# A change to a kernel

A Trainium2 kernel in raw Bass. Each change is traced through the code before it is run; then its result is given, and at the end why.

## The inputs

The reference program's inputs, by name, type and shape:

~~~text
x: float32 [4, 512, 512]
ctx_512: float32 [4, 512, 128]
L0_xattn_W_k: float32 [128, 128]
L0_xattn_b_k: float32 [128]
L0_xattn_ln_gamma: float32 [512]
L0_xattn_ln_beta: float32 [512]
L0_ffn_Wg: float32 [8, 512]
L0_ffn_W1: float32 [8, 352, 512]
L0_ffn_W2: float32 [8, 352, 512]
L0_ffn_W3: float32 [8, 512, 352]
~~~

## The kernel

This version passes the check below. Parts that the changes do not touch are left out, as marked.

~~~python
from contextlib import ExitStack
import numpy as np
import concourse.bass as bass
from concourse import mybir
ALU = mybir.AluOpType
ACT = mybir.ActivationFunctionType
F32, F16, BF16, I32, U32 = mybir.dt.float32, mybir.dt.float16, mybir.dt.bfloat16, mybir.dt.int32, mybir.dt.uint32
AX = mybir.AxisListType
P = 128
B, N, D = 4, 512, 512
C = 128
E, H = 8, 352
T = B * N
TPB = N // P
G = T // P
DC = D // P
HCH = [(0, 128), (128, 128), (256, 96)]
HC = len(HCH)
TOPK = 2
NT = (TOPK * T + E * (P - 1)) // P
NQ = NT + 1
ROW = D + 4
XEPS, SEPS = 1e-5, 1e-6
NTHR = T // P
W12N, W3N = DC * 2 * H, HC * D
WH = W12N // 2
# ... lines 27 to 33 left out
GROUPS = ((0, 4), (4, 4), (8, 4), (12, 4))
WARM_GATHER = 20
WARM_ROWS = 6
WARM_SLOT = 12
# ... lines 38 to 43 stand in the diff
        return
    eng.wait_ge(sem, value)
def build(nc, x, xT, ctxT, wkT, bk, gamma, beta, wgT, w12, w3, out):
    ctx = ExitStack()
    with ctx:
        def sb(name, shape, dt=F32):
            return ctx.enter_context(nc.sbuf_tensor(name, shape, dt))
        def sem(name):
            return ctx.enter_context(nc.semaphore(name))
        bank = [ctx.enter_context(nc.psum_tensor(f"bank{i}", [P, 512], F32)) for i in range(8)]
        n_table = nc.dram_tensor("n_table", [T, ROW], F32, kind="Internal").ap()
        Wp = sb("Wp", [P, (E + 1) * 2 * W12N], F16)
# ... lines 56 to 58 left out
        w3p = [stage[:, o:o + W3N].bitcast(F16) for o in (0, DC * N)]
        xT_s = [stage[:, 0:DC * N], Wp[:, 0:2 * DC * N].bitcast(F32)]
# ... lines 61 to 77 left out
        x1_s = sb("x1_s", [P, 2, D])
        n_s = sb("n_s", [P, 2, D])
        n_t = [n_s[:, 0, :], n_s[:, 1, :], x1_s[:, 0, :], x1_s[:, 1, :]]
        nT_s = sb("nT_s", [P, 2, D])
        junk = sb("junk", [P, D])
        ident = sb("ident", [P, P])
        below = sb("below", [P, P], F16)
        ones16 = sb("ones16", [P, P], F16)
        iota = sb("iota", [P, P])
        thr = sb("thr", [P, NTHR])
# ... lines 88 to 94 stand in the diff
        spare_p = sb("spare_p", [1, 16])
        ones = sb("ones", [P, P])
        guard = sb("guard", [P, E])
        up_s = sb("up_s", [P, 3])
# ... lines 99 to 101 left out
        wsum = sb("wsum", [P, E])
        wrs = sb("wrs", [P, E])
# ... lines 104 to 114 left out
        zero8 = sb("zero8", [P, E])
# ... lines 116 to 122 left out
        lmin = sb("lmin", [P, 2])
        esum = sb("esum", [P, 2])
        einv = sb("einv", [P, 2])
# ... lines 126 to 131 stand in the diff
        dlt = sb("dlt", [P, G])
        edl = sb("edl", [P, G])
        wden = sb("wden", [P, G])
        wrow = sb("wrow", [P, G, 4])
        oh = sb("oh", [P, G, TOPK, E], F16)
        cnt = sb("cnt", [P, E])
        cmp_n = sb("cmp_n", [P, E, NTHR])
        ntile = sb("ntile", [P, E])
        tend = sb("tend", [P, E])
        start = sb("start", [P, E])
        pick = sb("pick", [P, TPB * TOPK, E])
        eoff = sb("eoff", [P, TPB, E], F16)
        emask = sb("emask", [P, E])
        ecode = sb("ecode", [P, E])
        epart = sb("epart", [P, E])
        espread = sb("espread", [P, E])
        jcol = sb("jcol", [P, 1])
        csum = sb("csum", [P, len(GROUPS), E], F16)
        qstart = sb("qstart", [P, 1])
        sel = sb("sel", [P, NQ], F16)
        tabT = sb("tabT", [P, P], F16)
        posi = sb("posi", [P, G * TOPK], I32)
        qi = sb("qi", [P, G * TOPK], I32)
        ri = sb("ri", [P, G * TOPK], I32)
        qf = sb("qf", [P, G * TOPK], F16)
        rf = sb("rf", [P, G * TOPK], F16)
        steps8 = sb("steps8", [P, P, TPB * TOPK], F16)
        tok16 = sb("tok16", [P, G, TOPK], F16)
        tfree = sb("tfree", [P, 2 * NQ])
        gidx = sb("gidx", [P, NQ], U32)
        sidx = sb("sidx", [P, NQ], U32)
        ecol = sb("ecol", [P, NQ])
        ecoli = sb("ecoli", [P, NQ], I32)
# ... lines 165 to 170 stand in the diff
        ng = [ng_s[:, k, :] for k in range(3)]
        nTm = [v[:, :].bitcast(F16) for v in (kvg_s, kv_s)]
        act_a = [L_s[:, k, 0:H] for k in range(2)]
        hid = [x1_s[:, k, 0:H] for k in range(2)]
        hT = [n_s[:, k, 0:HC * P].bitcast(F16).rearrange("p (k c m) -> p k (c m)", k=2, m=P) for k in range(2)]
# ... lines 176 to 180 left out
        s_const = sem("s_const")
        s_key = sem("s_key")
        s_gam = sem("s_gam")
        s_cin = sem("s_cin")
        s_zst = sem("s_zst")
        s_xT = [sem(f"s_xT{b}") for b in range(B)]
        s_ctx = [sem(f"s_ctx{b}") for b in range(B)]
        s_xl = [sem(f"s_xl{g}") for g in range(G)]
        s_w = [sem(f"s_wl{i}") for i in range(E)]
        s_w3 = [sem(f"s_w3_{i}") for i in range(E)]
        s_wg, s_wq, s_wqp, s_wmax, s_wrs, s_wsc, s_wrec, s_winv = [
            sem(n) for n in ("s_wg", "s_wq", "s_wqp", "s_wmax", "s_wrs", "s_wsc", "s_wrec", "s_winv")]
        s_hi, s_lo = sem("s_hi"), sem("s_lo")
        s_w3q, s_w3qp, s_w3s, s_w3r, s_w3sc, s_w3rec, s_yinv, s_yt = [
            sem(n) for n in ("s_w3q", "s_w3qp", "s_w3s", "s_w3r", "s_w3sc", "s_w3rec", "s_yinv", "s_yt")]
        s_w3h, s_w3l = sem("s_w3h"), sem("s_w3l")
        s_stn = [sem(f"s_stn{i}") for i in range(4)]
        s_wst = sem("s_wst")
        s_zr = sem("s_zr")
        s_ups = sem("s_ups")
        s_ngam = sem("s_ngam")
        s_kvp, s_kv, s_kneg, s_kvc, s_kvjp, s_kvj = [sem(n) for n in ("s_kvp", "s_kv", "s_kneg", "s_kvc", "s_kvjp", "s_kvj")]
        s_Gp, s_G, s_op, s_o, s_ogp, s_prod, s_mp, s_msq, s_kvg = [
            sem(n) for n in ("s_Gp", "s_G", "s_op", "s_o", "s_ogp", "s_prod", "s_mp", "s_msq", "s_kvg")]
        s_dl, s_ed, s_wd, s_w1, s_w2, s_wi = [sem(n) for n in ("s_dl", "s_ed", "s_wd", "s_w1", "s_w2", "s_wi")]
        s_bn, s_mv, s_va, s_al, s_S, s_T, s_L, s_E, s_ei, s_x1 = [
            sem(n) for n in ("s_bn", "s_mv", "s_va", "s_al", "s_S", "s_T", "s_L", "s_E", "s_ei", "s_x1")]
        s_xn, s_sq, s_vr, s_rs, s_n, s_nTp, s_nT, s_scp, s_top, s_ti = [
            sem(n) for n in ("s_xn", "s_sq", "s_vr", "s_rs", "s_n", "s_nTp", "s_nT", "s_scp", "s_top", "s_ti")]
        s_r = sem("s_r")
        s_oh, s_cs, s_rank, s_cntp, s_pick, s_pos, s_rq, s_rqf, s_ohp, s_ohr, s_ohc, s_tab, s_sel, s_tabT, s_gp, s_et, s_eoff, s_esp, s_jcol = [
# ... lines 212 to 223 stand in the diff
            if all(isinstance(v, int) for _, v in waits):
                return
            if eng is nc.vector or eng.engine == nc.vector.engine:
                eng.memset(spare_v[:, site:site + 1], 0.0)
            else:
                eng.tensor_tensor(spare_p[0:1, site:site + 1], half[0:1, :], half[0:1, :], ALU.add)
# ... lines 230 to 235 left out
        def real(b):
            return 0 <= b < B
        def body_slots(b):
            return [(b - 1, TPB - 1)] + [(b, i) for i in range(TPB - 1)]
        def batches(slot):
            for b in range(B + 2):
# ... lines 242 to 247 left out
        def ring_free(eng, q):
            eng.wait_ge(s_eoff, 3)
            eng.wait_ge(s_op, B - 1)
            wait(eng, s_tab, min(q - 1, 2))
# ... lines 252 to 255 left out
        def _(eng):
# ... lines 257 to 274 left out
            def slot(b, i):
# ... lines 276 to 282 left out
                if i == 2 and real(b + 2) and b >= 0:
                    eng.wait_ge(s_op, b + 1)
                    eng.dma_start(xT_s[b % 2], xT[bass.ds(b + 2, 1)].rearrange("a p n -> p (a n)")).then_inc(s_xT[b + 2], 16)
# ... lines 286 to 288 left out
                if real(b1):
# ... lines 290 to 293 left out
                    eng.dma_start(nrows[bass.ds(g, 1), :, 0:D].rearrange("a p d -> (a p) d"), n_t[g % 4]).then_inc(s_stn[g % 4], 16)
            def router_store(b):
                eng.wait_ge(s_w2, b + 1)
                eng.wait_ge(s_wi, len(GROUPS) if b == B - 1 else b + 1)
                eng.dma_start(nrows[bass.ds(b * TPB, TPB), :, D:ROW].rearrange("g p k -> p g k"),
# ... lines 299 to 302 left out
            router_store(B - 1)
            eng.wait_ge(s_sct, 16 * NT)
        @block.gpsimd
        def _(eng):
            eng.memset(ident[:, :], 0.0).then_inc(s_const, 1)
# ... lines 308 to 317 stand in the diff
                              pattern=[[1, P]], channel_multiplier=-1).then_inc(s_const, 1)
            eng.memset(ones16[:, :], 1.0).then_inc(s_const, 1)
            eng.memset(zero8[:, :], 0.0).then_inc(s_const, 1)
            for dst, step, n, first, mul in ((iota, 1, P, 0, 0), (thr, P, NTHR, 0, 0), (tok1, P, G, 1, 1), (dump1, 0, 1, T + 1, 1),
                                             (ecode, NTHR, E, 0, 0), (epart, 0, E, 0, 1)):
# ... lines 323 to 332 stand in the diff
                g, k = g_of(b, i), i % 2
                eng.wait_ge(s_va, g + 1)
                wait(eng, s_T, g - 1)
                eng.tensor_tensor(alpha[:, k:k + 1], va[:, k:k + 1], half[:, :], ALU.pow).then_inc(s_al, 1)
# ... lines 337 to 351 stand in the diff
                eng.tensor_scalar(winv[:, :], wrec[:, :], up_s[:, 2:3], None, ALU.mult).then_inc(s_winv, 1)
            def router_weights(b):
                cols = bass.ds(b * TPB, TPB)
                eng.wait_ge(s_ed, b + 1)
                eng.tensor_tensor(wden[:, cols], edl[:, cols], ones[:, 0:TPB], ALU.add).then_inc(s_wd, 1)
                eng.wait_ge(s_wd, b + 1)
                w1 = wrow[:, cols, 0:1].rearrange("p g a -> p (g a)")
                w2 = wrow[:, cols, 1:2].rearrange("p g a -> p (g a)")
                wait(eng, s_w1, b)
                eng.tensor_tensor(w1, wden[:, cols], minus1[:, 0:TPB], ALU.pow).then_inc(s_w1, 1)
                eng.wait_ge(s_w1, b + 1)
                wait(eng, s_w2, b)
                eng.tensor_tensor(w2, edl[:, cols], w1, ALU.mult).then_inc(s_w2, 1)
            def gamma_keys(b):
# ... lines 366 to 368 left out
                eng.tensor_tensor(kvg_s[:, :], kv_s[:, :], gam_s[:, :], ALU.mult).then_inc(s_kvg, 1)
            def slot(b, i):
                bn_, in_ = lead(b, i)
                b1, i1 = lag(b, i, 1)
# ... lines 373 to 398 stand in the diff
            batches(slot)
            router_weights(B - 1)
            eng.wait_ge(s_idx, 1)
            for i in range(4):
                eng.wait_ge(s_stn[i], 16 * G // 4)
            eng.wait_ge(s_wst, 16 * B)
# ... lines 405 to 415 left out
            for g in range(G):
# ... lines 417 to 428 left out
        def _(eng):
# ... lines 430 to 463 left out
            def slot(b, i):
# ... lines 465 to 474 left out
                if real(b):
# ... lines 476 to 478 left out
                    eng.activation(L_s[:, k, :], L_s[:, k, :], ACT.Exp, scale=-1.0, bias=lmin[:, k:k + 1],
                                   accum_out=esum[:, k:k + 1]).then_inc(s_E, 1)
                if i == 2 and real(b + 1):
# ... lines 482 to 484 left out
                if real(bn_) and i < TPB - 1:
                    scaled(bn_, in_)
                b1, i1 = lag(b, i, 1)
                if real(b1) and i > 0:
                    row_squares(b1, i1)
                if real(b) and i == TPB - 1:
                    row_squares(b, i)
                if real(bn_) and i == TPB - 1:
                    scaled(bn_, in_)
                if i == 3 and real(b + 2):
                    kv_evac(b + 2)
                if i == 0 and real(b + 1):
# ... lines 497 to 502 stand in the diff
                eng.wait_ge(s_w3[e], 16)
                wait(eng, s_w3q, k)
                eng.activation(w3junk, W3[:, e * W3N:(e + 1) * W3N], ACT.Square, accum_out=w3sq[:, e:e + 1]).then_inc(s_w3q, 1)
# ... lines 506 to 512 stand in the diff
                eng.wait_ge(s_wsc, 1)
                wait(eng, s_lo, 2 * k - 1)
                eng.activation(Wp[:, 2 * k * W12N + h * WH:2 * k * W12N + (h + 1) * WH], wst[k][:, h * WH:(h + 1) * WH],
                               ACT.Copy, scale=wscale[:, k:k + 1]).then_inc(s_hi, 1)
            def weight_loads(n):
                if n in W12_LOAD_SLOT:
                    e = 1 + W12_LOAD_SLOT.index(n)
                    eng.dma_start(wst[e], w12[e]).then_inc(s_w[e], 16)
                if n in W3_LOAD_SLOT:
                    e = W3_ORDER[W3_LOAD_SLOT.index(n)]
                    if e < TPB:
                        for g in range(e * W3N // D, (e + 1) * W3N // D):
                            eng.wait_ge(s_xl[g], 32)
                        eng.wait_ge(s_n, (e + 1) * W3N // D)
                    eng.dma_start(W3[:, e * W3N:(e + 1) * W3N], w3[e]).then_inc(s_w3[e], 16)
            eng.wait_ge(s_key, 16 * 3)
            kv_evac(0)
            kvj_evac(0)
# ... lines 531 to 544 stand in the diff
                    eng.activation(w3p[t % 2][:, c * D:(c + 1) * D], W3[:, bass.ds(e * W3N + c * D, D)], ACT.Copy,
                                   scale=w3sc[:, bass.ds(e, 1)]).then_inc(s_w3h, 1)
            def tile(t):
                r, e = t % 2, None
                if t < NT:
# ... lines 550 to 552 left out
                    eng.activation(act_a[r], bank[r][:, 0:H], ACT.Silu, scale=winv[:, bass.ds(e, 1)]).then_inc(s_a, 1)
                if t > 0:
                    eng.wait_ge(s_hTp, t)
                    wait(eng, s_yp, t - 2)
                    eng.activation(hTf[1 - r] if t <= PLAIN else hT[1 - r][:, 0, :], bank[6][:, 0:HC * P], ACT.Copy).then_inc(s_hT, 1)
# ... lines 558 to 588 left out
        def _(eng):
# ... lines 590 to 617 left out
            def classes(q):
# ... lines 619 to 623 left out
                eng.tensor_tensor(oh[:, g0:g0 + m, :, :], wrow[:, g0:g0 + m, 2:4, None].to_broadcast([P, m, TOPK, E]),
                                  iota[:, None, None, 0:E].to_broadcast([P, m, TOPK, E]), ALU.is_equal).then_inc(s_oh, 1)
            def class_sums(q):
                g0, m = GROUPS[q]
                eng.wait_ge(s_oh, q + 1)
                with nc.allow_low_precision(reason="whole numbers up to 32"):
                    eng.tensor_reduce(csum[:, q, :], oh[:, 0:g0 + m, :, :].rearrange("p g k e -> p e (g k)"), AX.X, ALU.add).then_inc(s_cs, 1)
            def router(b):
                cols = bass.ds(b * TPB, TPB)
                eng.wait_ge(s_ti, TPB * (b + 1) + 1)
                eng.tensor_tensor(dlt[:, cols], top[:, :, 1],
                                  top[:, :, 0], ALU.subtract).then_inc(s_dl, 1)
            def places(q):
                g0, m = GROUPS[q]
                cols = slice(g0 * TOPK, (g0 + m) * TOPK)
                eng.wait_ge(s_rank, q + 1)
                wait(eng, s_pos, q)
                eng.tensor_tensor(pick[:, 0:m * TOPK, :].rearrange("p (g k) e -> p g k e", k=TOPK), oh[:, g0:g0 + m, :, :],
                                  bank[0][:, 0:m * E].rearrange("p (g e) -> p g e", e=E)[:, :, None, :].to_broadcast([P, m, TOPK, E]),
                                  ALU.mult).then_inc(s_pick, 1)
                eng.wait_ge(s_pick, q + 1)
                with nc.allow_low_precision(reason="whole numbers up to 16384"):
                    eng.tensor_reduce(posi[:, cols], pick[:, 0:m * TOPK, :], AX.X, ALU.add).then_inc(s_pos, 1)
# ... lines 647 to 656 stand in the diff
                ring_free(eng, q)
                cols, ring = slice(g0 * TOPK, (g0 + m) * TOPK), slice(i0, i0 + m * TOPK)
                shape = [P, P, m * TOPK]
                eng.wait_ge(s_rqf, 2 * q + 1)
                eng.tensor_tensor(oh_r[:, a, :, ring], steps8[:, :, ring], rf[:, None, cols].to_broadcast(shape), ALU.is_equal).then_inc(s_ohp, 1)
                eng.wait_ge(s_rqf, 2 * q + 2)
                eng.tensor_tensor(oh_c[:, a, :, ring], steps8[:, :, ring], qf[:, None, cols].to_broadcast(shape), ALU.is_equal).then_inc(s_ohc, 1)
# ... lines 664 to 669 stand in the diff
            def diagonal(k):
                eng.wait_ge(s_wg, k + 1)
                eng.tensor_tensor_reduce(diag[:, :], bank[5][:, P:2 * P], ident[:, :], 1.0, 0.0, ALU.mult, ALU.add,
                                         wsq[:, k:k + 1]).then_inc(s_wq, 1)
            def new_row(b, i):
# ... lines 675 to 678 left out
                eng.scalar_tensor_tensor(x_s[g], L_s[:, k, :], einv[:, k:k + 1], x_s[g], ALU.mult, ALU.add).then_inc(s_x1, 1)
# ... lines 680 to 690 left out
            def w12_low(k, h):
# ... lines 692 to 695 left out
                cols = slice(h * WH, (h + 1) * WH)
# ... lines 697 to 700 left out
            def slot(b, i):
# ... lines 702 to 724 left out
                if i == TPB - 1 and real(bn_):
# ... lines 726 to 728 left out
                if real(b3):
                    g = g_of(b3, i3)
                    choices(b3, i3)
                    for q, (g0, m) in enumerate(GROUPS):
                        if g == g0 + m - 1:
                            classes(q)
                            if q + 1 < len(GROUPS):
# ... lines 736 to 738 left out
                if n == 2 * E:
                    weight_sums()
                if i == 0 and 1 < b < B:
# ... lines 742 to 754 stand in the diff
            eng.wait_ge(s_esp, 1)
            eng.tensor_tensor_reduce(espread[:, :], espread[:, :], emask[:, :], 1.0, 0.0, ALU.mult, ALU.add, jcol[:, :]).then_inc(s_jcol, 1)
            centre_keys(0)
            eng.wait_ge(s_gam, 16 * 2)
# ... lines 759 to 790 stand in the diff
                eng.tensor_tensor(w3sum[:, :], bank[6][:, HC * P:HC * P + E], guard[:, :], ALU.max).then_inc(s_w3s, 1)
            def raw_scale():
                eng.wait_ge(s_winv, 2)
                eng.scalar_tensor_tensor(yraw[:, :], winv[:, :], 2.0 ** 43, winv[:, :], ALU.mult, ALU.mult).then_inc(s_yraw, 1)
            def w3_scale():
                eng.wait_ge(s_w3r, 1)
                eng.tensor_scalar(w3sc[:, :], w3rs[:, :], WSCALE, None, ALU.mult).then_inc(s_w3sc, 1)
                eng.reciprocal(w3rec[:, :], w3rs[:, :]).then_inc(s_w3rec, 1)
                eng.wait_ge(s_w3rec, 1)
                eng.scalar_tensor_tensor(yinv[:, :], yraw[:, :], 2.0 ** -15, w3rec[:, :], ALU.mult, ALU.mult).then_inc(s_yinv, 1)
            def w3_low(t, e, c):
# ... lines 802 to 804 left out
                eng.wait_ge(s_w3h, HC * (t - PLAIN) + c + 1)
                eng.scalar_tensor_tensor(w3p[r][:, W3N + c * D:W3N + (c + 1) * D], W3[:, bass.ds(e * W3N + c * D, D)],
                                         w3sc[:, bass.ds(e, 1)], w3p[r][:, c * D:(c + 1) * D], ALU.mult, ALU.subtract).then_inc(s_w3l, 1)
# ... lines 808 to 814 stand in the diff
                if t < NT:
                    e = eng.value_load(ecoli[0:1, t:t + 1], min_val=0, max_val=E - 1)
                    eng.wait_ge(s_ng[t % 3], 16 * (t // 3 + 1))
# ... lines 818 to 821 left out
                    eng.tensor_scalar(wsel[:, :], ng[t % 3][:, D + 2:D + 4], ecol[:, t:t + 1], (yraw if t < PLAIN else yinv)[:, bass.ds(e, 1)],
                                      ALU.is_equal, ALU.mult).then_inc(s_ws, 1)
                    eng.wait_ge(s_ws, t + 1)
                    wait(eng, s_y, t - 1)
                    eng.tensor_tensor_reduce(wmul[:, :], wsel[:, :], ng[t % 3][:, D:D + 2], 1.0, 0.0, ALU.mult, ALU.add,
                                             wm[:, r:r + 1]).then_inc(s_wm, 1)
                if t > PLAIN:
                    eng.wait_ge(s_hT, t)
                    eng.tensor_tensor(hT[1 - r][:, 1, :], bank[6][:, 0:HC * P], hT[1 - r][:, 0, :], ALU.subtract).then_inc(s_hl, 1)
                if t < NT:
# ... lines 832 to 837 left out
                    eng.scalar_tensor_tensor(hid[r], bank[2 + r][:, 0:H], winvh[:, bass.ds(e, 1)], act_a[r], ALU.mult, ALU.mult).then_inc(s_h, 1)
# ... lines 839 to 857 left out
        def _(eng):
            tabled = []
            def warm(moving, times, home=5):
# ... lines 861 to 866 stand in the diff
                eng.wait_ge(s_oh, q + 1)
                wait(eng, s_cs, q)
                eng.wait_ge(s_kv, B)
                if q > 0:
                    eng.wait_ge(s_prod, B)
                    eng.wait_ge(s_pick, q)
                eng.matmul(bank[0][:, 0:m * E], ones16[:, :], eoff[:, 0:m, :].rearrange("p a e -> p (a e)"), start=True, stop=False)
                for a in range(m):
                    if q > 0:
                        eng.matmul(bank[0][:, a * E:(a + 1) * E], ones16[:, :], csum[:, q - 1, :], start=False, stop=False,
                                   skip_group_check=True)
                    for k in range(TOPK):
                        if a > 0:
                            eng.matmul(bank[0][:, a * E:m * E], ones16[:, :], oh[:, g0:g0 + m - a, k, :], start=False, stop=False,
                                       skip_group_check=True)
                for k in range(TOPK):
                    mm = eng.matmul(bank[0][:, 0:m * E], below[:, :], oh[:, g0:g0 + m, k, :], start=False, stop=(k == TOPK - 1))
                mm.then_inc(s_rank, 1)
            def counts():
                eng.wait_ge(s_wmax, 1)
                eng.wait_ge(s_cs, len(GROUPS) - 1)
                eng.wait_ge(s_oh, len(GROUPS))
                eng.matmul(bank[1][:, 0:E], ones16[:, :], csum[:, len(GROUPS) - 2, :], start=True, stop=False)
                for g in range(G - TPB, G):
                    for k in range(TOPK):
                        mm = eng.matmul(bank[1][:, 0:E], ones16[:, :], oh[:, g, k, :], start=False, stop=(g == G - 1 and k == TOPK - 1))
                mm.then_inc(s_cntp, 1)
            def table(q):
                g0, m = GROUPS[q]
                i0, a = g0 % TPB * TOPK, g0 // TPB % 2
                eng.wait_ge(s_ohc, q + 1)
# ... lines 898 to 905 stand in the diff
                if b > 0:
                    eng.wait_ge(s_ctx[b], 16)
                eng.matmul(bank[0][:, :], wk_s[:, :], ctx_s[:, bass.ds(b * N, N)], start=True, stop=True).then_inc(s_kvp, 1)
            def turn_keys(b):
                eng.wait_ge(s_kvc, b + 1)
                wait(eng, s_msq, b)
                for c in range(TPB):
                    mm = eng.transpose(bank[1][:, c * C:(c + 1) * C], kv_s[:, c * P:(c + 1) * P], ident[:, :])
                mm.then_inc(s_kvjp, 1)
            def gram(b):
                if b == B - 1:
# ... lines 917 to 919 left out
                for c in range(TPB):
                    mm = eng.matmul(bank[0][:, 0:C], kvj_s[:, c, :], kvj_s[:, c, :], start=(c == 0), stop=(c == TPB - 1))
                mm.then_inc(s_Gp, 1)
            def outs(b, half_):
# ... lines 924 to 926 left out
                for c in range(2 * half_, 2 * half_ + 2):
                    mm = eng.matmul(bank[1][:, :], kvj_s[:, c, :], xT_s[b % 2][:, c * N:(c + 1) * N], start=(c == 0), stop=(c == DC - 1))
# ... lines 929 to 934 left out
            def squares(b):
                eng.wait_ge(s_prod, b + 1)
                for i in range(TPB):
                    mm = eng.matmul(bank[1][:, i:i + 1], prod_s[:, i * P:(i + 1) * P], ones[:, 0:1], start=True, stop=True)
# ... lines 939 to 945 left out
            def turn_n(b, i):
                if real(b):
# ... lines 948 to 950 left out
                    for c in range(DC):
                        mm = eng.transpose(bank[6][:, c * P:(c + 1) * P], n_t[g % 4][:, c * P:(c + 1) * P], ident[:, :])
                    mm.then_inc(s_nTp, 1)
            def weight_norms(n):
                eng.wait_ge(s_msq, B)
                eng.wait_ge(s_wq, E)
                eng.matmul(bank[1][:, E:2 * E], ones[:, :], wsq[:, :], start=True, stop=True).then_inc(s_wqp, 1)
            def weight_gram(k, first, last):
                eng.wait_ge(s_w[k], 16)
                wait(eng, s_wq, k)
                for c in range(first, last):
                    w_ = upper[k][:, c * P:(c + 1) * P]
                    mm = eng.matmul(bank[5][:, P:2 * P], w_, w_, start=(c == 0), stop=(c == W12N // P - 1))
                if last == W12N // P:
                    mm.then_inc(s_wg, 1)
            def router(b, i):
# ... lines 967 to 970 left out
                else:
                    eng.wait_ge(s_T, G)
                for c in range(DC):
                    mm = eng.matmul(score_bank(g)[:, 0:E], nT_s[:, i % 2, c * P:(c + 1) * P], wg_s[:, c, :], start=(c == 0), stop=(c == DC - 1))
                mm.then_inc(s_scp, 1)
# ... lines 976 to 996 stand in the diff
                    drain(n)
                    return
                b3, i3 = lag(b, i, 4)
                if real(b3):
# ... lines 1001 to 1003 left out
                if i == 2 and real(b + 1):
                    outs(b + 1, 1)
                if i == 0 and b > 1:
                    rank(b - 2)
                ba, ia = lead(b, i, 2)
                if real(ba) and i != 2:
                    sims(ba, ia)
                if i == 3 and real(b + 1):
                    squares(b + 1)
                if i == 3 and real(b + 2):
                    keys(b + 2)
                if i == 0 and real(b + 1):
                    turn_keys(b + 1)
                if n > GRAM_SLOTS[E - 1][-1]:
                    if n == 2 * E - 1:
                        eng.wait_ge(s_wq, E)
# ... lines 1020 to 1032 stand in the diff
                if i == 2 and real(b + 1):
                    gram_outs(b + 1)
                    sims(ba, ia)
            eng.wait_ge(s_const, NCONST)
            warm(ones16[:, :], WARM_START)
            eng.wait_ge(s_key, 16 * 3)
            keys(0)
            warm(ones16[:, :], 2 * WARM_SLOT)
            turn_keys(0)
            warm(ones16[:, :], WARM_SLOT)
# ... lines 1043 to 1051 left out
            eng.matmul(bank[6][:, 0:NQ], tabT[:, :], sel[:, :], start=True, stop=True).then_inc(s_gp, 1)
            warm(oh[:, :, :, :].rearrange("p g k e -> p (g k e)"), WARM_GATHER, 7)
            def turn_rows(t):
                if t < NT:
                    eng.wait_ge(s_ng[t % 3], 16 * (t // 3 + 1))
                    wait(eng, s_ml, t)
                    for c in range(DC):
                        mm = eng.transpose(bank[5][:, c * P:(c + 1) * P], ng[t % 3][:, c * P:(c + 1) * P], ident[:, :])
                    mm.then_inc(s_mTp, 1)
            def up(e, which, r):
                for c in range(DC):
                    n_high, n_low = [nTm[r][:, k * D + c * P:k * D + (c + 1) * P] for k in range(2)]
                    w_high, w_low = [Wp[:, bass.ds(e * (2 * W12N) + (k * W12N + (2 * c + which) * H), H)] for k in range(2)]
                    for k, (n_, w_) in enumerate(((n_high, w_high), (n_high, w_low), (n_low, w_high))):
                        mm = eng.matmul(bank[2 * which + r][:, 0:H], n_, w_, start=(c == 0 and k == 0),
                                        stop=(c == DC - 1 and k == 2))
                return mm
            def down(t, e):
                r = t % 2
                if t < PLAIN:
                    eng.wait_ge(s_hT, t + 1)
                    wait(eng, s_y, t - 1)
                    for c, (h0, n) in enumerate(HCH):
                        mm = eng.matmul(ybank(t)[:, :], hTf[r][0:n, c * P:(c + 1) * P], W3[0:n, bass.ds(e * W3N + c * D, D)], start=(c == 0),
# ... lines 1076 to 1080 left out
                for c, (h0, n) in enumerate(HCH):
                    h_high, h_low = [hT[r][0:n, k, c * P:(c + 1) * P] for k in range(2)]
                    w_high, w_low = [w3p[r][0:n, k * W3N + c * D:k * W3N + (c + 1) * D] for k in range(2)]
                    for k, (h_, w_) in enumerate(((h_high, w_high), (h_low, w_high), (h_high, w_low))):
                        mm = eng.matmul(ybank(t)[:, :], h_, w_, start=(c == 0 and k == 0), stop=(c == HC - 1 and k == 2))
                return mm
            def tile(t, before):
# ... lines 1088 to 1097 left out
                if t > 0:
# ... lines 1099 to 1103 left out
                    for c, (h0, n) in enumerate(HCH):
                        mm = eng.transpose(bank[6][0:n, c * P:(c + 1) * P], hid[1 - r][:, h0:h0 + n], ident[:, :])
                    if t == PLAIN - 1:
                        eng.wait_ge(s_w3q, E)
                        mm = eng.matmul(bank[6][:, HC * P:HC * P + E], ones[:, :], w3sq[:, :], start=True, stop=True,
                                        skip_group_check=True)
# ... lines 1110 to 1153 left out
~~~

## The check

Each version is built for the chip and then run in the instruction-level simulator with its race detector on. The run must end, and the outputs must be finite and agree with the reference within bounds. A version can fail by a data race, a semaphore race, a deadlock, NaN or inf, wrong values, a read of memory that it has not written, or a refusal by the build. The simulator fills memory that was never written with NaN and refuses most reads of bytes that still belong to an earlier tile.

## Change 1, to the kernel above

~~~diff
--- before.py
+++ after.py
@@ -38,6 +38,7 @@
 GRAM_SLOTS = ((1,), (2,), (3, 4), (5, 6), (7, 8), (9, 10), (11, 12), (13, 14))
 WARM_START = 48
 NSCALE = 2.0 ** 10
+ROOT_D = D ** 0.5
 WSCALE = 2.0 ** 15
 def wait(eng, sem, value):
     if isinstance(value, int) and value <= 0:
@@ -88,7 +89,6 @@
         tok1 = sb("tok1", [P, G])
         dump1 = sb("dump1", [P, 1])
         half = sb("half", [P, 1])
-        inv_d = sb("inv_d", [P, 1])
         eps_x = sb("eps_x", [P, 1])
         spare_v = sb("spare_v", [1, 16])
         spare_a = sb("spare_a", [P, 2])
@@ -126,6 +126,9 @@
         xneg = sb("xneg", [P, 4])
         ssq = sb("ssq", [P, 2])
         vr = sb("vr", [P, 2])
+        iota16 = sb("iota16", [P, P], F16)
+        colr = sb("colr", [P, TPB * TOPK])
+        colq = sb("colq", [P, TPB * TOPK])
         rstd = sb("rstd", [P, 2])
         top = sb("top", [P, TPB, 8])
         topi = sb("topi", [P, TPB, 8], U32)
@@ -165,6 +168,8 @@
         COLS = TPB * TOPK
         oh_r = xT_s[0][:, 0:P * COLS].bitcast(F16).rearrange("p (a r c) -> p a r c", r=P, c=COLS)
         oh_c = xT_s[0][:, P * COLS:2 * P * COLS].bitcast(F16).rearrange("p (a r c) -> p a r c", r=P, c=COLS)
+        last_r = xT_s[0][:, P * COLS // 2:P * COLS].bitcast(F16).rearrange("p (c r) -> p c r", r=P)
+        last_q = xT_s[0][:, P * COLS + P * COLS // 2:2 * P * COLS].bitcast(F16).rearrange("p (c r) -> p c r", r=P)
         cmp_t = beta_s[:, 0:NQ * E].rearrange("p (t e) -> p t e", e=E)
         zrow = prod_s
         w3junk = nT_s[:, :, :].rearrange("p a n -> p (a n)")[:, 0:W3N // 2].bitcast(BF16)
@@ -212,12 +217,13 @@
             sem(n) for n in ("s_oh", "s_cs", "s_rank", "s_cntp", "s_pick", "s_pos", "s_rq", "s_rqf", "s_ohp", "s_ohr", "s_ohc", "s_tab",
                              "s_sel", "s_tabT", "s_gp", "s_et", "s_eoff", "s_esp", "s_jcol")]
         s_idx = sem("s_idx")
+        s_i16, s_col = sem("s_i16"), sem("s_col")
         s_ng = [sem(f"s_ng{i}") for i in range(3)]
         s_mTp, s_mT, s_ml, s_ap, s_a, s_bp, s_h, s_hTp, s_hT, s_hl, s_yp, s_y, s_ws, s_wm = [
             sem(n) for n in ("s_mTp", "s_mT", "s_ml", "s_ap", "s_a", "s_bp", "s_h", "s_hTp", "s_hT", "s_hl", "s_yp", "s_y", "s_ws", "s_wm")]
         s_sct = sem("s_sct")
         s_yraw = sem("s_yraw")
-        NCONST = 20
+        NCONST = 19
         def hold(eng, site, *waits):
             for s, v in waits:
                 wait(eng, s, v)
@@ -308,10 +314,9 @@
             eng.memset(below[:, :], 1.0).then_inc(s_const, 1)
             eng.memset(ones[:, :], 1.0).then_inc(s_const, 1)
             eng.memset(half[:, :], -0.5).then_inc(s_const, 1)
-            eng.memset(inv_d[:, :], 1.0 / D).then_inc(s_const, 1)
-            eng.memset(eps_x[:, :], XEPS).then_inc(s_const, 1)
+            eng.memset(eps_x[:, :], D * XEPS).then_inc(s_const, 1)
             eng.memset(guard[:, :], 1e-30).then_inc(s_const, 1)
-            eng.wait_ge(s_const, 7)
+            eng.wait_ge(s_const, 6)
             eng.affine_select(out=ident[:, :], in_=ident[:, :], compare_op=ALU.not_equal, fill=1.0, base=0,
                               pattern=[[-1, P]], channel_multiplier=1).then_inc(s_const, 1)
             eng.affine_select(out=below[:, :], in_=below[:, :], compare_op=ALU.is_gt, fill=0.0, base=0,
@@ -323,10 +328,10 @@
                 eng.iota(dst[:, :], [[step, n]], base=first, channel_multiplier=mul,
                          allow_small_or_imprecise_dtypes=True).then_inc(s_const, 1)
             eng.memset(emask[:, :], 1.0).then_inc(s_const, 1)
-            eng.wait_ge(s_const, 18)
+            eng.wait_ge(s_const, 17)
             eng.affine_select(out=emask[:, :], in_=emask[:, :], compare_op=ALU.is_ge, fill=0.0, base=0,
                               pattern=[[-NTHR, E]], channel_multiplier=1).then_inc(s_const, 1)
-            eng.wait_ge(s_const, 19)
+            eng.wait_ge(s_const, 18)
             eng.affine_select(out=emask[:, :], in_=emask[:, :], compare_op=ALU.is_ge, fill=0.0, base=NTHR - 1,
                               pattern=[[NTHR, E]], channel_multiplier=-1).then_inc(s_const, 1)
             def scale(b, i):
@@ -337,15 +342,18 @@
             def norm(b, i):
                 g, k = g_of(b, i), i % 2
                 eng.wait_ge(s_sq, g + 1)
-                eng.tensor_scalar(vr[:, k:k + 1], ssq[:, k:k + 1], inv_d[:, 0:1], eps_x[:, 0:1], ALU.mult, ALU.add).then_inc(s_vr, 1)
+                eng.tensor_tensor(vr[:, k:k + 1], ssq[:, k:k + 1], eps_x[:, :], ALU.add).then_inc(s_vr, 1)
                 eng.wait_ge(s_vr, g + 1)
                 wait(eng, s_n, g - 1)
                 eng.tensor_tensor(rstd[:, k:k + 1], vr[:, k:k + 1], half[:, :], ALU.pow).then_inc(s_rs, 1)
                 hold(eng, 0, (s_rs, g + 1), (s_stn[g % 4], 16 * (g // 4)), (s_nTp, g - 3))
                 eng.tensor_scalar(n_t[g % 4], x_s[g], xneg[:, g % 4:g % 4 + 1], rstd[:, k:k + 1], ALU.add, ALU.mult).then_inc(s_n, 1)
             def weight_scale():
+                eng.wait_ge(s_wmax, 1)
+                eng.tensor_tensor(wrs[:, :], wsum[:, :], half[:, 0:1].to_broadcast([P, E]), ALU.pow).then_inc(s_wrs, 1)
                 eng.wait_ge(s_wrs, 1)
                 eng.tensor_scalar(wscale[:, :], wrs[:, :], up_s[:, 0:1], None, ALU.mult).then_inc(s_wsc, 1)
+            def weight_inverse():
                 eng.tensor_scalar(winvh[:, :], wrs[:, :], up_s[:, 1:2], None, ALU.mult).then_inc(s_winv, 1)
                 eng.tensor_tensor(wrec[:, :], wsum[:, :], wrs[:, :], ALU.mult).then_inc(s_wrec, 1)
                 eng.wait_ge(s_wrec, 1)
@@ -373,26 +381,25 @@
                 if real(bn_) and i in (1, 2):
                     scale(bn_, in_)
                 n = TPB * (b + 1) + i - (TPB - 1)
+                if i == 2 and real(b - 2) and b < B:
+                    router_weights(b - 2)
                 if real(b1):
                     norm(b1, i1)
                 if real(bn_) and i in (0, 3):
                     scale(bn_, in_)
-                if i == 2 and real(b - 2) and b < B:
-                    router_weights(b - 2)
                 if n == 2 * E + 1:
-                    eng.wait_ge(s_wmax, 1)
-                    eng.tensor_tensor(wrs[:, :], wsum[:, :], half[:, 0:1].to_broadcast([P, E]), ALU.pow).then_inc(s_wrs, 1)
                     weight_scale()
                     router_weights(2)
+                    weight_inverse()
                 if i == 1 and real(b + 1):
                     gamma_keys(b + 1)
-                if n == 17:
+                if n == 13:
                     eng.wait_ge(s_mp, B)
                     eng.memset(zrow[:, :], 0.0).then_inc(s_zr, 1)
             for k, v in enumerate((WSCALE, 2.0 ** 7 / (WSCALE * NSCALE), 1.0 / (WSCALE * NSCALE))):
                 eng.memset(up_s[:, k:k + 1], v).then_inc(s_ups, 1)
             eng.memset(minus1[:, :], -1.0).then_inc(s_ups, 1)
-            eng.wait_ge(s_const, 20)
+            eng.wait_ge(s_const, NCONST)
             eng.memset(thr[:, 0:1], -1.0).then_inc(s_ups, 1)
             gamma_keys(0)
             eng.wait_ge(s_ups, 5)
@@ -497,6 +504,7 @@
                     kvj_evac(b + 1)
                 if n == 20:
                     w12_high(0, 0)
+                    router_exp(B - 1)
                     w12_high(0, 1)
             def w3_square(k):
                 e = W3_ORDER[k]
@@ -506,7 +514,7 @@
             def router_exp(b):
                 eng.wait_ge(s_dl, b + 1)
                 cols = bass.ds(b * TPB, TPB)
-                eng.activation(edl[:, cols], dlt[:, cols], ACT.Exp).then_inc(s_ed, 1)
+                eng.activation(edl[:, cols], dlt[:, cols], ACT.Exp, scale=ROOT_D).then_inc(s_ed, 1)
             def w12_high(k, h):
                 if k >= E:
                     return
@@ -531,14 +539,13 @@
             gram_copy(0)
             o_evac(0)
             batches(slot)
-            router_exp(B - 1)
             eng.wait_ge(s_tab, len(GROUPS))
             eng.activation(tabT[:, :], bank[5][:, 0:P], ACT.Copy).then_inc(s_tabT, 1)
             def mT_evac(t):
                 if t < NT:
                     eng.wait_ge(s_mTp, t + 1)
                     wait(eng, s_bp, t - 1)
-                    eng.activation(nTm[t % 2][:, 0:D], bank[5][:, :], ACT.Copy, scale=NSCALE).then_inc(s_mT, 1)
+                    eng.activation(nTm[t % 2][:, 0:D], bank[5][:, :], ACT.Copy, scale=NSCALE * ROOT_D).then_inc(s_mT, 1)
             def w3_high(t, e, c):
                 if PLAIN <= t < NT:
                     wait(eng, s_yp, t - 1)
@@ -647,10 +654,11 @@
                 eng.wait_ge(s_pos, q + 1)
                 eng.tensor_scalar(ri[:, cols], posi[:, cols], P - 1, None, ALU.bitwise_and).then_inc(s_rq, 1)
                 eng.tensor_scalar(qi[:, cols], posi[:, cols], 7, None, ALU.arith_shift_right).then_inc(s_rq, 1)
+                row, col = (colr[:, :], colq[:, :]) if q == len(GROUPS) - 1 else (rf[:, cols], qf[:, cols])
                 eng.wait_ge(s_rq, 2 * q + 1)
-                eng.tensor_copy(rf[:, cols], ri[:, cols]).then_inc(s_rqf, 1)
+                eng.tensor_copy(row, ri[:, cols]).then_inc(s_rqf, 1)
                 eng.wait_ge(s_rq, 2 * q + 2)
-                eng.tensor_copy(qf[:, cols], qi[:, cols]).then_inc(s_rqf, 1)
+                eng.tensor_copy(col, qi[:, cols]).then_inc(s_rqf, 1)
             def columns(q):
                 g0, m = GROUPS[q]
                 i0, a = g0 % TPB * TOPK, g0 // TPB % 2
@@ -664,6 +672,10 @@
                 eng.wait_ge(s_ohp, q + 1)
                 eng.tensor_tensor(oh_r[:, a, :, ring], oh_r[:, a, :, ring],
                                   tok16[:, g0:g0 + m, :].rearrange("p g k -> p (g k)")[:, None, :].to_broadcast(shape), ALU.mult).then_inc(s_ohr, 1)
+            def last_column(c):
+                g = G - TPB + c // TOPK
+                eng.tensor_scalar(last_r[:, c, :], iota16[:, :], colr[:, c:c + 1], tok1[:, g:g + 1], ALU.is_equal, ALU.mult).then_inc(s_col, 1)
+                eng.tensor_scalar(last_q[:, c, :], iota16[:, :], colq[:, c:c + 1], None, ALU.is_equal).then_inc(s_col, 1)
             def weight_sums():
                 eng.wait_ge(s_wqp, 1)
                 eng.tensor_tensor(wsum[:, :], bank[1][:, E:2 * E], guard[:, :], ALU.max).then_inc(s_wmax, 1)
@@ -742,13 +754,14 @@
                     places(b - 2)
                 if n == 18:
                     places(2)
-                if n in (11, 14, 19):
-                    columns((n - 11) // 3 if n < 18 else 2)
+                if n in (11, 16, 18):
+                    columns((11, 16, 18).index(n))
             eng.memset(spare_v[:, 12:13], 0.0).then_inc(s_scp, 1)
             eng.memset(spare_v[:, 13:14], 0.0).then_inc(s_scp, 1)
             eng.memset(spare_v[:, 15:16], 0.0).then_inc(s_ti, 1)
             eng.wait_ge(s_const, NCONST)
             eng.tensor_copy(steps8[:, :, :], iota[:, :, None].to_broadcast([P, P, TPB * TOPK])).then_inc(s_eoff, 1)
+            eng.tensor_copy(iota16[:, :], iota[:, :]).then_inc(s_i16, 1)
             eng.tensor_copy(tok16[:, :, :], tok1[:, :, None].to_broadcast([P, G, TOPK])).then_inc(s_eoff, 1)
             eng.tensor_copy(eoff[:, :, :], ecode[:, None, :].to_broadcast([P, TPB, E])).then_inc(s_eoff, 1)
             eng.tensor_tensor(espread[:, :], epart[:, :], ecode[:, :], ALU.subtract).then_inc(s_esp, 1)
@@ -759,32 +772,45 @@
             eng.tensor_scalar(gam_s[:, :], gam_s[:, :], -1.0, None, ALU.mult).then_inc(s_ngam, 1)
             eng.tensor_scalar(beta_s[:, :], beta_s[:, :], -1.0, None, ALU.mult).then_inc(s_ngam, 1)
             batches(slot)
-            steps = [0]
-            def then(ins):
-                steps[0] += 1
-                ins.then_inc(s_r, 1)
-                eng.wait_ge(s_r, steps[0])
             last = len(GROUPS) - 1
+            places(last)
+            eng.wait_ge(s_i16, 1)
+            ring_free(eng, last)
+            eng.wait_ge(s_rqf, 2 * last + 2)
+            last_column(0)
             eng.wait_ge(s_ups, 5)
             eng.wait_ge(s_cntp, 1)
-            then(eng.tensor_tensor(cmp_n[:, :, :], bank[1][:, 0:E, None].to_broadcast([P, E, NTHR]),
-                                   thr[:, None, :].to_broadcast([P, E, NTHR]), ALU.is_gt))
-            then(eng.tensor_reduce(ntile[:, :], cmp_n[:, :, :], AX.X, ALU.add))
-            then(eng.tensor_tensor_scan(tend[:, :], ntile[:, :], zero8[:, :], 0.0, ALU.add, ALU.add))
-            then(eng.tensor_tensor(start[:, :], tend[:, :], ntile[:, :], ALU.subtract))
+            eng.tensor_tensor(cmp_n[:, :, :], bank[1][:, 0:E, None].to_broadcast([P, E, NTHR]),
+                              thr[:, None, :].to_broadcast([P, E, NTHR]), ALU.is_gt).then_inc(s_r, 1)
+            last_column(1)
+            eng.wait_ge(s_r, 1)
+            eng.tensor_reduce(ntile[:, :], cmp_n[:, :, :], AX.X, ALU.add).then_inc(s_r, 1)
+            last_column(2)
+            eng.wait_ge(s_r, 2)
+            eng.tensor_tensor_scan(tend[:, :], ntile[:, :], zero8[:, :], 0.0, ALU.add, ALU.add).then_inc(s_r, 1)
+            last_column(3)
+            eng.wait_ge(s_r, 3)
+            eng.tensor_tensor(start[:, :], tend[:, :], ntile[:, :], ALU.subtract).then_inc(s_r, 1)
+            last_column(4)
+            eng.wait_ge(s_r, 4)
             eng.wait_ge(s_jcol, 1)
-            then(eng.tensor_tensor_reduce(espread[:, :], start[:, :], emask[:, :], 1.0, 0.0, ALU.mult, ALU.add, qstart[:, :]))
+            eng.tensor_tensor_reduce(espread[:, :], start[:, :], emask[:, :], 1.0, 0.0, ALU.mult, ALU.add, qstart[:, :]).then_inc(s_r, 1)
+            for c in range(5, TPB * TOPK):
+                last_column(c)
+            eng.wait_ge(s_r, 5)
             eng.tensor_scalar(sel[:, :], iota[:, 0:NQ], jcol[:, 0:1], qstart[:, 0:1], ALU.subtract, ALU.is_equal).then_inc(s_sel, 1)
-            places(last)
-            columns(last)
+            eng.tensor_tensor(cmp_t, iota[:, 0:NQ, None].to_broadcast([P, NQ, E]),
+                              tend[:, None, :].to_broadcast([P, NQ, E]), ALU.is_ge).then_inc(s_r, 1)
             eng.wait_ge(s_gp, 1)
             eng.tensor_scalar(gidx[:, :], bank[6][:, 0:NQ], -1.0, 0.0, ALU.add, ALU.max).then_inc(s_idx, 1)
-            then(eng.tensor_scalar(tfree[:, 0:NQ], bank[6][:, 0:NQ], 0.0, dump1[:, 0:1], ALU.is_equal, ALU.mult))
+            eng.tensor_scalar(tfree[:, 0:NQ], bank[6][:, 0:NQ], 0.0, dump1[:, 0:1], ALU.is_equal, ALU.mult).then_inc(s_r, 1)
+            eng.wait_ge(s_r, 6)
+            eng.tensor_reduce(ecol[:, :], cmp_t, AX.X, ALU.add).then_inc(s_r, 1)
+            eng.wait_ge(s_r, 7)
             eng.scalar_tensor_tensor(sidx[:, :], bank[6][:, 0:NQ], -1.0, tfree[:, 0:NQ], ALU.add, ALU.add).then_inc(s_idx, 1)
-            then(eng.tensor_tensor(cmp_t, iota[:, 0:NQ, None].to_broadcast([P, NQ, E]),
-                                   tend[:, None, :].to_broadcast([P, NQ, E]), ALU.is_ge))
-            then(eng.tensor_reduce(ecol[:, :], cmp_t, AX.X, ALU.add))
-            then(eng.tensor_scalar(ecol[:, :], ecol[:, :], float(E - 1), None, ALU.min))
+            eng.wait_ge(s_r, 8)
+            eng.tensor_scalar(ecol[:, :], ecol[:, :], float(E - 1), None, ALU.min).then_inc(s_r, 1)
+            eng.wait_ge(s_r, 9)
             eng.tensor_copy(ecoli[:, :], ecol[:, :]).then_inc(s_et, 1)
             def w3_sums():
                 eng.wait_ge(s_hTp, PLAIN - 1)
@@ -808,7 +834,7 @@
             def low_rows(t):
                 if t < NT:
                     eng.wait_ge(s_mT, t + 1)
-                    eng.scalar_tensor_tensor(nTm[t % 2][:, D:2 * D], bank[5][:, :], NSCALE, nTm[t % 2][:, 0:D], ALU.mult,
+                    eng.scalar_tensor_tensor(nTm[t % 2][:, D:2 * D], bank[5][:, :], NSCALE * ROOT_D, nTm[t % 2][:, 0:D], ALU.mult,
                                              ALU.subtract).then_inc(s_ml, 1)
             def tile(t):
                 r = t % 2
@@ -861,6 +887,9 @@
                 for _ in range(times):
                     eng.matmul(bank[home][:, P:P + moving.shape[-1]], ones16[:, :], moving, start=home != 5 or not tabled, stop=True,
                                skip_group_check=True)
+            def warm_beside(times):
+                for _ in range(times):
+                    eng.matmul(bank[5][:, 2 * P:3 * P], ones16[:, :], ones16[:, :], start=False, stop=True, skip_group_check=True)
             def rank(q):
                 g0, m = GROUPS[q]
                 eng.wait_ge(s_eoff, 3)
@@ -898,8 +927,16 @@
                 eng.wait_ge(s_ohr, q + 1)
                 for c in range(m * TOPK):
                     mm = eng.matmul(bank[5][:, 0:P], oh_c[:, a, :, i0 + c], oh_r[:, a, :, i0 + c], start=(q == 0 and c == 0),
-                                    stop=(q == len(GROUPS) - 1 and c == m * TOPK - 1), skip_group_check=True)
+                                    stop=False, skip_group_check=True)
                 tabled.append(q)
+                mm.then_inc(s_tab, 1)
+            def last_table():
+                for c in range(TPB * TOPK):
+                    eng.wait_ge(s_col, 2 * (c + 1))
+                    mm = eng.matmul(bank[5][:, 0:P], last_q[:, c, :], last_r[:, c, :], start=False, stop=(c == TPB * TOPK - 1),
+                                    skip_group_check=True)
+                    if c < TPB * TOPK - 1:
+                        warm(ones16[:, :], 2)
                 mm.then_inc(s_tab, 1)
             def keys(b):
                 wait(eng, s_prod, b)
@@ -976,21 +1013,23 @@
             def drain(n):
                 if n == 17:
                     router(B - 1, 0)
+                    warm(ones16[:, :], WARM_SLOT)
                     turn_n(B - 1, 2)
                     router(B - 1, 1)
                 if n == 18:
+                    rank(2)
+                    warm(ones16[:, :], WARM_SLOT // 2)
                     turn_n(B - 1, 3)
-                    rank(2)
                     router(B - 1, 2)
+                    warm(ones16[:, :], WARM_SLOT // 2)
                 if n == 19:
                     router(B - 1, 3)
                 if n == 20:
-                    warm(ones16[:, :], WARM_SLOT)
+                    table(1)
+                    rank(3)
                     counts()
-                    rank(3)
                     table(2)
-                    warm(ones16[:, :], 3 * WARM_SLOT)
-                    table(3)
+                    last_table()
             def slot(b, i):
                 n = TPB * (b + 1) + i - (TPB - 1)
                 if b >= B:
@@ -1020,13 +1059,15 @@
                     warm(ones16[:, :], WARM_SLOT)
                 for k, slots in enumerate(GRAM_SLOTS):
                     if n in slots:
+                        if k == E - 1 and n == slots[-1]:
+                            warm_beside(WARM_SLOT // 2)
                         h, part = slots.index(n), W12N // P // len(slots)
                         weight_gram(k, h * part, (h + 1) * part)
+                        if k == E - 1 and n != slots[-1]:
+                            warm_beside(WARM_SLOT // 2)
                 turn_n(*lag(b, i, 2))
                 if n == 15:
-                    eng.wait_ge(s_wq, E)
                     table(0)
-                    table(1)
                 if i == 1 and real(b + 1):
                     gram(b + 1)
                     outs(b + 1, 0)
~~~

### Trace

1. Hunks in order.
   - `ROOT_D` is added. `inv_d` goes. `iota16` (256 B per partition), `colr` and `colq` (32 B each) come.
   - `last_r` and `last_q` are views on `xT_s[0]`. `s_i16` and `s_col` are new. `NCONST` goes 20 to 19.
   - GpSimd: `eps_x = D*XEPS`, constant waits 7/18/19 to 6/17/18, `norm` by an add, `weight_scale` split, `router_weights` moved, `zrow` memset at n=13.
   - ScalarE: `router_exp(B - 1)` at n=20, scales by `ROOT_D`.
   - VectorE: group 3 goes through `last_column`. `columns` runs at 11, 16, 18. The tail gets explicit `s_r` waits.
   - TensorE: `warm_beside`, `last_table`, reordered drains, `table(1)` at n=20, one `s_wq` wait removed.

2. Constants. ident, below, ones, half, eps_x, guard make 6, which matches the wait. Two selects give 8, ones16 and zero8 give 10, six iotas 16, emask 17. The select after the wait for 17 gives 18, and the last gives 19 = `NCONST`. The counts agree.

3. Scaling. `rstd` becomes (ssq + D·eps)^-0.5, which is the old value divided by sqrt(D). Scores shrink by the same factor, ranking is unchanged, and `scale=ROOT_D` in `router_exp` restores the difference. `mT_evac` and `low_rows` both use `NSCALE * ROOT_D`, so high and low halves match the old size. `eps_x[:, :]` is [P,1], as are `vr` and `ssq` slices. Values are preserved.

4. Views. `oh_r` is f32 columns 0:1024 as (a=2, r=128, c=8). `last_r` is 512:1024, exactly a=1, with 1024 f16. `last_q` is 1536:2048, exactly a=1 of `oh_c`. Can `last_column(0)` overwrite group 1 before `table(1)` has read it? `ring_free(eng, last)` waits `s_tab >= min(2, 2)`, which means tables 0 and 1 completed. TensorE matmuls complete in program order, so 2 names table(1). The same wait orders VectorE's own earlier writes there, since table(1) waited on `s_ohc` and `s_ohr`.

5. Operands of `last_column`. `iota16` is written under `s_i16`, waited before use. `colr` and `colq` are covered by `s_rqf >= 8`. For c=0, g=12; for c=7, g=15, the same (g k) order as `cols`. Token numbers reach 2048, exact in f16. Pointer scalars `colr` and `tok1` are both F32, and so share one dtype, as VectorE needs for two scalars in one instruction.

6. `last_table` waits 2, 4, ..., 16 on `s_col`; each column gives two increments from VectorE alone. `stop=False` in `table` only moves the end to the last matmul. `s_tab` reaches 4 once; ScalarE's `wait_ge(s_tab, len(GROUPS))` then reads bank 5, and no warm matmul follows the last one inside `last_table`. The interleaved `warm` calls write columns P:2P with `start=False`, because `tabled` is no longer empty. So the table bits survive.

7. Is bank 5 exposed by the removed `eng.wait_ge(s_wq, E)` before `table(0)`? VectorE's `diagonal(7)` reads bank 5. At n=15 the kept lines are `if n == 2 * E - 1: eng.wait_ge(s_wq, E)`, and 2·8−1 = 15, earlier in the same slot. The removed wait was a duplicate.

8. `warm_beside` at n=13 stands after the first half of `weight_gram(7)`, which waited `s_wq >= 7`; at n=14 it stands before the second half, and `diagonal(7)` cannot start before `s_wg >= 8`. No reader is in bank 5. The Trainium skill's PSUM page says a matmul without first_mm overwrites where the bit is clear and clears nothing. The c=0 start cleared the bank, so columns 2P:3P are overwritten, then accumulated, and the gram in P:2P is intact.

9. Table order. `columns(0)` at 11 follows `places(0)` at n=9; `columns(1)` at 16 follows `places(1)` at n=13; at n=18 `places(2)` precedes `columns(2)`, whose `ring_free` needs `s_tab >= 1`, from TensorE's n=15. Does the move of `table(1)` to n=20 block VectorE? Only `ring_free(last)` needs 2, after `places(last)`. TensorE issues table(1), rank(3), counts, table(2), last_table. Table(1) needs columns(1), rank(3) needs `s_pick >= 3` from `places(2)`, and table(2) needs columns(2). All are inside VectorE's batches. No cycle in the printed order.

10. `rank(2)` now precedes `turn_n(B-1, 3)`. It needs `s_oh >= 3`, from row 11, whose score was issued by `lag(b, i, 4)` at n=16. The VectorE slot of `choices` for row 11 is left out; nothing printed makes it depend on row 15's transpose.

11. `counts` against `places(last)`: banks 1 and 0 differ. `rank(3)` rewrites bank 0 only after `s_pick >= 3`. `cmp_n` reads bank 1 after `s_cntp`.

12. Tail counts: cmp_n 1, ntile 2, tend 3, start 4, qstart 5, cmp_t 6, tfree 7, ecol 8, min 9. Reads: ntile after 1, scan after 2, start after 3, espread after 4 and `s_jcol`, sel after 5, `cmp_t` reads `tend` after 3, the reduce after 6, sidx after 7, min after 8, `ecoli` after 9. Each same-engine read has its wait. VectorE is FIFO, and the increments come in order. `cmp_t` sits on `beta_s` (320 columns) and is now written before `s_gp`; the readers of beta are left out, but `s_cntp` already implies that all 16 rows were classified.

13. GpSimd. `weight_scale` still waits `s_wmax`, then `s_wrs`, and `weight_inverse` waits `s_wrec`. The `zrow` memset overlays `prod_s`, read last by `squares(3)` at TensorE n=12; `wait_ge(s_mp, B)` covers it, and the slot 13 wait looks back only one slot. `router_weights(b - 2)` before `norm` waits `s_ed`; the ScalarE slot of that exp is left out, two batches back in data.

14. ScalarE n=20: `router_exp(B - 1)` sits between the halves of `w12_high(0, ...)`. A cycle would need VectorE to wait for `s_hi` 2 before `router(B - 1)`. That placement is left out, so this is only residual risk. `weight_inverse` after `router_weights(2)` has no printed consumer before the tail.

15. Weighing. No printed line yields a fault. The riskiest new access is `last_column` writing over the a=1 ring, closed by `ring_free(eng, last)` with `s_tab >= 2`. The second is bank 5 at n=15, closed by the kept `s_wq` wait. The remaining doubt is a deadlock through unprinted slot orders in steps 10, 13 and 14. The forecast is a pass.

Verdict before the run: it passes the check (chance of passing: 82 in 100).

### Result

The version passed the check. It also gave the right result on a Trainium2 chip.

## Why change 1 passed

A near version failed with a data race:

~~~text
PsumBankConflict: PSUM bank conflict (core 0): DVE READ(bank7) and the earlier PE WRITE(bank7) both use PSUM bank 7, partitions 0-31, and nothing orders them: the earlier instruction is PE instruction #429 and engine DVE is only synchronized with PE instructions through #409.
Prior Instruction I-6222 :  PE Matmult out=[dt.float32@bank7_set+128:[[512, 128], [1, 128]]] in=[dt.float16@ones16_set:[[128, 128], [1, 128]], dt.float16@ones16_set:[[128, 128], [1, 128]]] start_tensor_calc=True stop_tensor_calc=True tile_size=(128, 128) tile_position=(0, 0) 
[cut]
~~~

From that version to this one:

~~~diff
--- before.py
+++ after.py
@@ -888,4 +888,7 @@
                     eng.matmul(bank[home][:, P:P + moving.shape[-1]], ones16[:, :], moving, start=home != 5 or not tabled, stop=True,
                                skip_group_check=True)
+            def warm_beside(times):
+                for _ in range(times):
+                    eng.matmul(bank[5][:, 2 * P:3 * P], ones16[:, :], ones16[:, :], start=False, stop=True, skip_group_check=True)
             def rank(q):
                 g0, m = GROUPS[q]
@@ -1055,10 +1058,12 @@
                         eng.wait_ge(s_wq, E)
                     warm(ones16[:, :], WARM_SLOT)
-                if n in GRAM_SLOTS[E - 1]:
-                    warm(ones16[:, :], WARM_SLOT // 2, 7)
                 for k, slots in enumerate(GRAM_SLOTS):
                     if n in slots:
+                        if k == E - 1 and n == slots[-1]:
+                            warm_beside(WARM_SLOT // 2)
                         h, part = slots.index(n), W12N // P // len(slots)
                         weight_gram(k, h * part, (h + 1) * part)
+                        if k == E - 1 and n != slots[-1]:
+                            warm_beside(WARM_SLOT // 2)
                 turn_n(*lag(b, i, 2))
                 if n == 15:
~~~

The easiest break is a filler matmul sharing a PSUM bank with a VectorE read. `warm_beside` writes bank 5, which `diagonal(k)` also reads.

- At n=13 its six matmuls follow the first half of `weight_gram(7, ...)`, whose `wait(eng, s_wq, k)` required seven finished diagonals.
- At n=14 they precede the second half. `diagonal(7)` waits `s_wg` >= 8, which only that half's last matmul raises.

No printed bank 5 read can therefore meet them, and the passing run reports none from the lines left out. With `start=False` on columns 2P:3P they leave the open gram in P:2P and its written bits alone.

The near version issued `warm(ones16[:, :], WARM_SLOT // 2, 7)` before the gram. The message fits that line: PE write at `bank7_set+128`, both inputs `ones16_set`, `start_tensor_calc=True`. The only other printed filler in bank 7 moves `oh`. DVE read bank 7 while synchronized only through PE #409, and the write was #429. The reader is not printed; likely it takes router scores from that bank.

The deciding rule is stated by the message and by the Trainium skill's PSUM page: two engines on one bank and quadrant need an order, even at different columns. That page describes the chip collision as an error with mostly wrong reads. The near version on a chip is not run.

The trace in hindsight. The forecast was right. Step 8 decided it: it placed both `warm_beside` calls between `s_wq` >= 7 and the increment that brings `s_wg` to 8, and showed that `start=False` leaves the gram intact. The closing step ranked `last_column` and bank 5 at n=15 as riskiest and did not name this filler. Steps 10, 13 and 14 rested partly on left-out slot lines. The simulator pass settles their deadlock doubts for the checker, and the separate correct chip run shows that it completed there. Step 12's unseen readers of `beta_s` raised no race in the simulator run.

To carry over. When filler matmuls are added or moved to another PSUM bank, find every other engine's access to that bank and the wait on each side, whatever the columns; if an accumulation is open there, also check that the filler does not use `start=True`.
